# First full version of a two-block pre-norm graph network: sorted-edge running sum and max over 128 partitions, with gathers, one-hot degree counts, cross-partition carries and node-wise projections in four rounds

A Trainium2 kernel in raw Bass, reviewed for correctness before it was run.

## The reference

~~~python
import numpy as np
import jax
import jax.numpy as jnp
def _softmax(x, axis=-1):
    return jax.nn.softmax(x, axis=axis)
def _gelu(x):
    return jax.nn.gelu(x, approximate=True)
def _silu(x):
    return jax.nn.silu(x)
def _sigmoid(x):
    return jax.nn.sigmoid(x)
def _layernorm(x, axis=-1, eps=1e-05):
    m = jnp.mean(x, axis=axis, keepdims=True)
    v = jnp.var(x, axis=axis, keepdims=True)
    return (x - m) / jnp.sqrt(v + eps)
def _scatter_add(tgt, idx, src, axis=0):
    return tgt.at[idx].add(src)
def _segment_sum(src, seg, n):
    return jax.ops.segment_sum(src, seg, n)
kernel_name = 'mk_gnn_preln_d2_gnn_r8_b67702'
def setup_inputs(seed: int=0):
    np.random.seed(seed)
    _w = jnp.asarray
    def _rec_inputs():
        import jax
        import jax.numpy as jnp
        _gk = jax.random.key(seed)
        x = -0.0001006 + 1 * jax.random.normal(jax.random.fold_in(_gk, 1), (12500, 96), jnp.float32)
        src = jax.random.randint(jax.random.fold_in(_gk, 2), (200000,), 0, 12500, jnp.int32)
        dst = jax.random.randint(jax.random.fold_in(_gk, 3), (200000,), 0, 12500, jnp.int32)
        _o = jnp.argsort(dst, stable=True)
        src = src[_o]
        dst = dst[_o]
        edge_attr_32 = 0.000196303 + 1.00016 * jax.random.normal(jax.random.fold_in(_gk, 12), (200000, 32), jnp.float32)
        return (x, src, dst, edge_attr_32)
    x, src, dst, edge_attr_32 = _rec_inputs()
    def _L0_gnn_setup():
        import jax, jax.numpy as jnp
        import numpy as np
        N_NODES = 6250
        N_EDGES = 100000
        D_FEAT = 96
        L = 0.5
        key = jax.random.key(seed)
        k1, k2, k3 = jax.random.split(key, 3)
        h = jax.random.normal(k1, (N_NODES, D_FEAT), dtype=jnp.float32)
        src = jax.random.randint(k2, (N_EDGES,), 0, N_NODES, dtype=jnp.int64)
        dst = jax.random.randint(k3, (N_EDGES,), 0, N_NODES, dtype=jnp.int64)
        return {'h': h, 'src': src, 'dst': dst}
    _L0_gnn_all = _L0_gnn_setup()
    _L0_gnn_in = {k: v for k, v in _L0_gnn_all.items() if k in ()}
    del _L0_gnn_all
    def _L1_gnn_setup():
        import jax, jax.numpy as jnp
        import numpy as np
        N, E = (6250, 100000)
        DIN = DOUT = 96
        DE = 32
        def _egnn_conv(x, src, dst, edge_attr, W_msg, W_edge, W_root, b):
            msg = x[src] @ W_msg + edge_attr @ W_edge
            agg = jax.ops.segment_max(msg, dst, num_segments=x.shape[0])
            agg = jnp.where(jnp.isneginf(agg), 0.0, agg)
            return agg + x @ W_root + b
        key = jax.random.key(seed)
        ks = jax.random.split(key, 10)
        rn = lambda k, sh, sc: jax.random.normal(k, sh, jnp.float32) * sc
        return {'X': rn(ks[0], (N, DIN), 1.0), 'edge_index': jax.random.randint(ks[1], (2, E), 0, N, jnp.int32), 'edge_attr': rn(ks[2], (E, DE), 1.0), 'W1_msg': rn(ks[3], (DIN, DOUT), DIN ** (-0.5)), 'W1_edge': rn(ks[4], (DE, DOUT), DE ** (-0.5)), 'W1_root': rn(ks[5], (DIN, DOUT), DIN ** (-0.5)), 'b1': jnp.zeros((DOUT,), jnp.float32), 'W2_msg': rn(ks[6], (DOUT, DOUT), DOUT ** (-0.5)), 'W2_edge': rn(ks[7], (DE, DOUT), DE ** (-0.5)), 'W2_root': rn(ks[8], (DOUT, DOUT), DOUT ** (-0.5)), 'b2': jnp.zeros((DOUT,), jnp.float32)}
    _L1_gnn_all = _L1_gnn_setup()
    _L1_gnn_in = {k: v for k, v in _L1_gnn_all.items() if k in ('W1_msg', 'W1_edge', 'W1_root', 'b1', 'W2_msg', 'W2_edge', 'W2_root', 'b2')}
    del _L1_gnn_all
    return {'x': x, 'src': src, 'dst': dst, 'edge_attr_32': edge_attr_32, 'L1_gnn_W1_msg': _L1_gnn_in['W1_msg'], 'L1_gnn_W1_edge': _L1_gnn_in['W1_edge'], 'L1_gnn_W1_root': _L1_gnn_in['W1_root'], 'L1_gnn_b1': _L1_gnn_in['b1'], 'L1_gnn_W2_msg': _L1_gnn_in['W2_msg'], 'L1_gnn_W2_edge': _L1_gnn_in['W2_edge'], 'L1_gnn_W2_root': _L1_gnn_in['W2_root'], 'L1_gnn_b2': _L1_gnn_in['b2']}
def reference(x, src, dst, edge_attr_32, L1_gnn_W1_msg, L1_gnn_W1_edge, L1_gnn_W1_root, L1_gnn_b1, L1_gnn_W2_msg, L1_gnn_W2_edge, L1_gnn_W2_root, L1_gnn_b2):
    import jax
    import jax.numpy as jnp
    def _L0_gnn_ref(h, src, dst):
        import jax, jax.numpy as jnp
        import numpy as np
        N_NODES = 6250
        N_EDGES = 100000
        D_FEAT = 96
        L = 0.5
        N = h.shape[0]
        deg = jax.ops.segment_sum(jnp.ones_like(dst, dtype=h.dtype), dst, num_segments=N)
        inv_deg = (1.0 / jnp.maximum(deg, 1.0))[:, None]
        def mean_agg(x):
            msg_sum = jax.ops.segment_sum(x[src], dst, num_segments=N)
            return msg_sum * inv_deg
        neigh1 = mean_agg(h)
        neigh2 = mean_agg(neigh1)
        return L * neigh1 + (1.0 - L) * neigh2
    def _L1_gnn_ref(X, edge_index, edge_attr, W1_msg, W1_edge, W1_root, b1, W2_msg, W2_edge, W2_root, b2):
        import jax, jax.numpy as jnp
        import numpy as np
        N, E = (6250, 100000)
        DIN = DOUT = 96
        DE = 32
        def _egnn_conv(x, src, dst, edge_attr, W_msg, W_edge, W_root, b):
            msg = x[src] @ W_msg + edge_attr @ W_edge
            agg = jax.ops.segment_max(msg, dst, num_segments=x.shape[0])
            agg = jnp.where(jnp.isneginf(agg), 0.0, agg)
            return agg + x @ W_root + b
        src, dst = (edge_index[0], edge_index[1])
        c1 = jax.nn.leaky_relu(_egnn_conv(X, src, dst, edge_attr, W1_msg, W1_edge, W1_root, b1))
        c2 = jax.nn.leaky_relu(_egnn_conv(c1, src, dst, edge_attr, W2_msg, W2_edge, W2_root, b2))
        return c2
    edge_index = jnp.stack([src, dst])
    h = jnp.maximum(_layernorm(x, axis=-1), 0.0)
    x = x + _L0_gnn_ref(h, src, dst)
    h = jnp.maximum(_layernorm(x, axis=-1), 0.0)
    x = x + _L1_gnn_ref(h, edge_index, edge_attr_32, L1_gnn_W1_msg, L1_gnn_W1_edge, L1_gnn_W1_root, L1_gnn_b1, L1_gnn_W2_msg, L1_gnn_W2_edge, L1_gnn_W2_root, L1_gnn_b2)
    return x
_drawn_inputs = setup_inputs
def setup_inputs(seed=0):
    import zlib
    import numpy as np
    out = dict(_drawn_inputs(seed))
    spreads = {'L1_gnn_b1': (0.0, 0.308), 'L1_gnn_b2': (0.0, 0.31)}
    factors = {}
    for name, (base, spread) in spreads.items():
        noise = np.random.default_rng([zlib.crc32(name.encode()), seed]).standard_normal(out[name].shape)
        drawn = base * np.exp(spread * noise) if base else spread * noise
        out[name] = jnp.asarray(drawn.astype(out[name].dtype))
    for name, factor in factors.items():
        out[name] = (out[name] * factor).astype(out[name].dtype)
    return out
~~~

## The kernel

A first version; none has passed the check yet.

The kernel gives each partition a contiguous share of the destination-sorted edges. In each of four rounds it gathers source rows, keeps a segmented running sum (rounds 0 and 1) or running max (rounds 2 and 3) along the share, and stores it to DRAM. A transposed scan over the partition ends carries segments across partition borders, one row per partition is corrected, and each node then gathers the running row at its last edge. Layer norm, scaling, projections and leaky ReLU run on seven-tile chunks in two slots, with hand-placed semaphores between all five engines.

~~~python
from contextlib import ExitStack
import numpy as np
import concourse.bass as bass
from concourse import mybir
F32 = mybir.dt.float32
BF16 = mybir.dt.bfloat16
I32 = mybir.dt.int32
U32 = mybir.dt.uint32
ALU = mybir.AluOpType
ACT = mybir.ActivationFunctionType
P = 128
N, D = 12500, 96
E, DE = 200000, 32
COLS = E // P
REST = E - P * COLS
SHARE = COLS + 1
UNIT = 11
UNITS = COLS // UNIT
PAIRS = UNITS // 2
TILES = -(-N // P)
CHUNK = 7
CHUNKS = TILES // CHUNK
CPAIRS = CHUNKS // 2
FULL = N // TILES
LEFT = N - FULL * TILES
NPAD = P * TILES
BIG = float(np.finfo(np.float32).max)
EPS = 1e-5
SLOPE = 0.01
ROUNDS = 4
BANK = 512
MSG_COLS = (4, 4, 3)
TRICK = 12582912.0
PREP_META = 21
PREP_MAX = 39
DEG_ALL = 13
assert UNIT * UNITS == COLS and UNITS % 2 == 0 and CHUNK * CHUNKS == TILES and CHUNKS % 2 == 0
assert sum(MSG_COLS) == UNIT and REST == 64
def gnn(nc, x, src, dst, eat, eat_tail, wm1, we1, wr1, b1, wm2, we2, wr2, b2, out):
    with ExitStack() as ctx:
        def sb(name, shape, dt=F32):
            return ctx.enter_context(nc.sbuf_tensor(name, shape, dt))
        def sem(name):
            return ctx.enter_context(nc.semaphore(name))
        def sems(name, of, slots=0):
            one = (lambda n: [sem(f"{n}_slot{s}") for s in range(slots)]) if slots else sem
            return {k: one(f"{name}_{k}") for k in of}
        tables = [nc.dram_tensor(f"table{r}", (NPAD, D), F32).ap() for r in range(ROUNDS)]
        running = nc.dram_tensor("running", (E, D), F32).ap()
        src_sb = sb("src_sb", [P, SHARE], I32)
        dst_sb = sb("dst_sb", [P, SHARE], I32)
        dstf = sb("dstf", [P, SHARE])
        before_i = sb("before_i", [P, 1], I32)
        dst_hi = sb("dst_hi", [P, SHARE])
        scr = sb("scr", [P, SHARE])
        meta = sb("meta", [P, UNITS, 3, UNIT])
        meta_tail = sb("meta_tail", [P, 3])
        mflag = sb("mflag", [P, UNITS, UNIT])
        mflag_tail = sb("mflag_tail", [P, 1])
        idx_u = sb("idx_u", [P, 2, UNIT], U32)
        meta_u = sb("meta_u", [P, 2, 3, UNIT])
        rows_u = sb("rows_u", [P, 2, UNIT, D])
        run_u = sb("run_u", [P, 2, UNIT, D])
        hot_u = sb("hot_u", [P, 2, UNIT, P + TILES], BF16)
        eat_u = sb("eat_u", [DE, 2, UNIT, P])
        idx_t = sb("idx_t", [P, 1], U32)
        rows_t = sb("rows_t", [P, D])
        hot_t = sb("hot_t", [P, P + TILES], BF16)
        eat_t = sb("eat_t", [DE, REST])
        last = sb("last", [P, D])
        zero = sb("zero", [P, D])
        small = sb("small", [P, 16])
        pidx, pge, plen, pstart, same0, cnt, thru, mthru, msame0 = (small[:, k:k + 1] for k in range(9))
        before = small[:, 9:10]
        thrub = sb("thrub", [P, D])
        thrurow = sb("thrurow", [D, 2, P])
        carryT = sb("carryT", [D, P + 1])
        fix_idx = sb("fix_idx", [P, 1], U32)
        fix_in = sb("fix_in", [P, D])
        fix_out = sb("fix_out", [P, D])
        xs = sb("xs", [P, TILES * D])
        root = sb("root", [P, TILES * D])
        scale = sb("scale", [P, 3, TILES])
        deg = sb("deg", [P, TILES])
        ends = sb("ends", [P, TILES])
        onesT = sb("onesT", [P, TILES])
        end_idx = sb("end_idx", [P, TILES], U32)
        prefix = sb("prefix", [P, 1])
        nidx = sb("nidx", [P, 2, CHUNK], U32)
        nrows = sb("nrows", [P, 2, CHUNK, D])
        nout = sb("nout", [P, 2, CHUNK, D])
        hbuf = sb("hbuf", [P, 2, CHUNK, D])
        hT = sb("hT", [D + 1, 2, CHUNK * P])
        stats = sb("stats", [P, 2, CHUNK, 6])
        mv = sb("mv", [P, 2, CHUNK, 2])
        std = sb("std", [P, 2, CHUNK])
        rstd = sb("rstd", [P, 2, CHUNK])
        nbias = sb("nbias", [P, 2, CHUNK])
        eps = sb("eps", [P, 1])
        ident = sb("ident", [P, P])
        upper = sb("upper", [P, P])
        iota_b = sb("iota_b", [P, P], BF16)
        wcat = sb("wcat", [D + 1, 2, 2 * D])
        we = sb("we", [DE, 2, D])
        ps = ctx.enter_context(nc.psum_tensor("ps", [P, 8 * BANK], F32))
        HIST = 6 * BANK
        MISC = 7 * BANK
        CARRY = 5 * BANK
        OUTS = 2 * BANK
        rounds, convs, projected = range(ROUNDS), (2, 3), (1, 2)
        s_dst, s_src, s_w, s_tail = sem("dst_in"), sem("src_in"), sem("weights_in"), sem("tails_in")
        s_x = sems("x_in", range(CPAIRS))
        const, xpad = sem("constants_made"), sem("x_padding_made")
        pool_go, dve_go = sem("pool_goes_on"), sem("dve_goes_on")
        prep, dveinit = sem("prep_steps"), sem("dve_init")
        idx_ready, meta_ready = sems("idx_ready", rounds), sems("meta_ready", rounds)
        landed = sems("rows_landed", rounds, 2)
        eat_in = sems("edge_features_in", convs, 2)
        msg_ready, msg_added = sems("messages_ready", convs), sems("messages_added", convs)
        col_done = sems("column_reduced", rounds)
        stored = sems("running_stored", rounds, 2)
        tail_idx, tail_rows = sem("tail_idx_ready"), sems("tail_rows_landed", rounds)
        last_ready, last_stored = sems("last_ready", rounds), sems("last_stored", rounds)
        hot_ready, hot_used = sem("onehots_ready"), sem("onehots_used")
        deg_ready, deg_steps, total_ready = sem("degrees_ready"), sem("degree_steps"), sem("prefix_ready")
        thru_ready = sem("through_row_ready")
        lastT, scanned, carry = sems("lastT_ready", rounds), sems("carry_scanned", rounds), sems("carry_ready", rounds)
        fix_got, fix_made, fixed = sems("fix_row_landed", rounds), sems("fix_made", rounds), sems("row_fixed", rounds)
        nidx_ready, nlanded = sems("node_idx_ready", rounds), sems("node_rows_landed", rounds, 2)
        rows_added, scaled = sems("rows_added", rounds), sem("rows_scaled")
        stats_done, aggr_done, std_done = (sems(n, (0, 1)) for n in ("stats_done", "aggr_done", "std_done"))
        rstd_done, nbias_done, normed = (sems(n, (0, 1)) for n in ("rstd_done", "nbias_done", "normed"))
        act_done = sems("leaky_done", convs)
        ht_ps, ht_sb = sems("transposed", projected), sems("transposes_copied", projected)
        prod, out_sb = sems("products_ready", projected), sems("table_rows_ready", projected)
        root_sb = sems("root_ready", projected)
        out_ready = sem("output_ready")
        tstored = sems("table_stored", rounds, 2)
        out_stored = sem("output_stored")
        def shares(flat, width=1):
            a, b = flat[0:REST * SHARE * width], flat[REST * SHARE * width:E * width]
            return (a.rearrange("(p k) -> p k", p=REST), b.rearrange("(p k) -> p k", p=P - REST))
        run_flat = running.rearrange("e d -> (e d)")
        run_lo, run_hi = shares(run_flat, D)
        def table_view(t):
            return t.rearrange("(p t) d -> p (t d)", p=P)
        block = ctx.enter_context(nc.Block())
        @block.sync
        def _(sp):
            lo, hi = shares(dst)
            sp.dma_start(dst_sb[0:REST, :], lo).then_inc(s_dst, 16)
            sp.dma_start(dst_sb[REST:P, 0:COLS], hi).then_inc(s_dst, 16)
            lo = dst[SHARE - 1:SHARE - 1 + SHARE * (REST - 1)].rearrange("(p k) -> p k", k=SHARE)[:, 0:1]
            sp.wait_ge(dveinit, 1)
            sp.dma_start(before_i[1:REST, :], lo, allow_slow_non_contiguous=True).then_inc(s_dst, 16)
            base = REST * SHARE - 1
            hi = dst[base:base + COLS * (P - REST)].rearrange("(p k) -> p k", k=COLS)[:, 0:1]
            sp.dma_start(before_i[REST:P, :], hi, allow_slow_non_contiguous=True).then_inc(s_dst, 16)
            xv = x[0:FULL * TILES, :].rearrange("(p t) d -> p (t d)", t=TILES)
            sp.wait_ge(xpad, 1)
            W = 2 * CHUNK * D
            for g in range(CPAIRS):
                sp.dma_start(xs[0:112, g * W:(g + 1) * W], xv[0:112, g * W:(g + 1) * W]).then_inc(s_x[g], 16)
                sp.dma_start(xs[112:FULL, g * W:(g + 1) * W], xv[112:FULL, g * W:(g + 1) * W]).then_inc(s_x[g], 16)
                if g == 0:
                    xl = x[FULL * TILES:N, :].rearrange("(p t) d -> p (t d)", p=1)
                    sp.dma_start(xs[FULL:P, 0:LEFT * D], xl).then_inc(s_x[g], 16)
            for q in range(CHUNKS):
                sp.wait_ge(normed[0], q + 1)
                sp.dma_start(table_view(tables[0])[:, q * CHUNK * D:(q + 1) * CHUNK * D],
                             hbuf[:, q % 2].rearrange("p t d -> p (t d)")).then_inc(tstored[0][q % 2], 16)
            for r in range(ROUNDS):
                def pair(i):
                    for s in range(2):
                        sp.wait_ge(col_done[r], i * (2 * UNIT) + UNIT * (s + 1))
                        at = bass.ds((i * 2 + s) * (UNIT * D), UNIT * D)
                        sp.dma_start(run_lo[:, at], run_u[0:REST, s].rearrange("p k d -> p (k d)")
                                     ).then_inc(stored[r][s], 16)
                        sp.dma_start(run_hi[:, at], run_u[REST:P, s].rearrange("p k d -> p (k d)")
                                     ).then_inc(stored[r][s], 16)
                with sp.Fori(0, PAIRS) as i:
                    pair(i)
                sp.wait_ge(last_ready[r], 2)
                sp.dma_start(run_lo[:, COLS * D:SHARE * D], last[0:REST, :]).then_inc(last_stored[r], 16)
                if r < ROUNDS - 1:
                    done = scaled if r == 0 else out_sb[r]
                    with sp.Fori(0, CPAIRS) as i:
                        for s in range(2):
                            sp.wait_ge(done, i * 2 + (s + 1))
                            sp.dma_start(table_view(tables[r + 1])[:, bass.ds((i * 2 + s) * (CHUNK * D), CHUNK * D)],
                                         nout[:, s].rearrange("p t d -> p (t d)")).then_inc(tstored[r + 1][s], 16)
                else:
                    ov = out[0:FULL * TILES, :].rearrange("(p t) d -> p (t d)", t=TILES)
                    with sp.Fori(0, CHUNKS) as q:
                        sp.wait_ge(out_ready, q + 1)
                        at = bass.ds(q * (CHUNK * D), CHUNK * D)
                        sp.dma_start(ov[0:112, at], xs[0:112, at]).then_inc(out_stored, 16)
                        sp.dma_start(ov[112:FULL, at], xs[112:FULL, at]).then_inc(out_stored, 16)
                    sp.dma_start(out[FULL * TILES:N, :].rearrange("(p t) d -> p (t d)", p=1),
                                 xs[FULL:P, 0:LEFT * D]).then_inc(out_stored, 16)
                    sp.wait_ge(out_stored, 16 * (2 * CHUNKS + 1))
        @block.gpsimd
        def _(pool):
            pool.memset(ident[:], 0.0).then_inc(const, 1)
            pool.memset(upper[:], 1.0).then_inc(const, 1)
            pool.wait_ge(const, 2)
            pool.affine_select(out=ident[:], in_=ident[:], compare_op=ALU.not_equal, fill=1.0, base=0,
                               pattern=[[-1, P]], channel_multiplier=1).then_inc(const, 1)
            pool.affine_select(out=upper[:], in_=upper[:], compare_op=ALU.is_gt, fill=0.0, base=0,
                               pattern=[[1, P]], channel_multiplier=-1).then_inc(const, 1)
            pool.iota(iota_b[:], pattern=[[1, P]], base=0, channel_multiplier=0,
                      allow_small_or_imprecise_dtypes=True).then_inc(const, 1)
            pool.iota(pidx, pattern=[[0, 1]], base=0, channel_multiplier=1,
                      allow_small_or_imprecise_dtypes=True).then_inc(const, 1)
            def gather(to, table, idx):
                return pool.indirect_dma_start(to, None, table[:, :], bass.IndirectOffsetOnAxis(idx, 0))
            for r in range(ROUNDS):
                for s in range(2):
                    pool.wait_ge(tstored[r][s], 16 * CPAIRS)
                def pair(i, first):
                    for s in range(2):
                        pool.wait_ge(idx_ready[r], i * 2 + (s + 1))
                        if not first:
                            pool.wait_ge(col_done[r], i * (2 * UNIT) + UNIT * (s + 1) - 2 * UNIT)
                        pool.sem_inc(pool_go, 1)
                        for c in range(UNIT):
                            gather(rows_u[:, s, c, :], tables[r], idx_u[:, s, c:c + 1]).then_inc(landed[r][s], 16)
                pair(0, True)
                with pool.Fori(1, PAIRS) as i:
                    pair(i, False)
                if r == 0:
                    pool.wait_ge(tail_idx, 1)
                else:
                    pool.wait_ge(last_ready[r - 1], 2)
                gather(rows_t[0:REST, :], tables[r], idx_t[0:REST, :]).then_inc(tail_rows[r], 16)
                for s in range(2):
                    pool.wait_ge(stored[r][s], 32 * PAIRS)
                pool.wait_ge(last_stored[r], 16)
                gather(fix_in[:, :], running, fix_idx[:, :]).then_inc(fix_got[r], 16)
                pool.wait_ge(fix_made[r], 1)
                pool.indirect_dma_start(running[:, :], bass.IndirectOffsetOnAxis(fix_idx[:, :], 0),
                                        fix_out[:, :], None).then_inc(fixed[r], 16)
                pool.wait_ge(fixed[r], 16)
                def npair(i, first):
                    for s in range(2):
                        pool.wait_ge(nidx_ready[r], i * 2 + (s + 1))
                        if not first:
                            if r < 2:
                                pool.wait_ge(rows_added[r], i * (2 * CHUNK) + CHUNK * (s + 1) - 2 * CHUNK)
                            else:
                                pool.wait_ge(act_done[r], i * 2 + (s + 1) - 2)
                            if r == 0:
                                pool.wait_ge(scaled, i * 2 + (s + 1) - 2)
                        pool.sem_inc(pool_go, 1)
                        for j in range(CHUNK):
                            gather(nrows[:, s, j, :], running, nidx[:, s, j:j + 1]).then_inc(nlanded[r][s], 16)
                npair(0, True)
                with pool.Fori(1, CPAIRS) as i:
                    npair(i, False)
        @block.scalar
        def _(act):
            lo, hi = shares(src)
            act.dma_start(src_sb[0:REST, :], lo).then_inc(s_src, 16)
            act.dma_start(src_sb[REST:P, 0:COLS], hi).then_inc(s_src, 16)
            act.wait_ge(dveinit, 2)
            for k, (wm, wr, b, wed) in enumerate(((wm1, wr1, b1, we1), (wm2, wr2, b2, we2))):
                act.dma_start(wcat[0:D, k, 0:D], wm).then_inc(s_w, 16)
                act.dma_start(wcat[0:D, k, D:2 * D], wr).then_inc(s_w, 16)
                act.dma_start(wcat[D:D + 1, k, D:2 * D], b.rearrange("(a d) -> a d", a=1)).then_inc(s_w, 16)
                act.dma_start(we[:, k, :], wed).then_inc(s_w, 16)
            act.dma_start(eat_t[:, :], eat_tail).then_inc(s_tail, 16)
            act.wait_ge(s_src, 32)
            act.copy(idx_t[0:REST, :], src_sb[0:REST, COLS:SHARE]).then_inc(tail_idx, 1)
            def norm(k, q, s, first):
                act.wait_ge(aggr_done[k], q * CHUNK + CHUNK)
                if not first:
                    act.wait_ge(rstd_done[k], q - 1)
                act.activation(std[:, s], mv[:, s, :, 1], ACT.Sqrt, bias=eps[:, 0:1]).then_inc(std_done[k], 1)
                act.wait_ge(nbias_done[k], q + 1)
                if not first:
                    if k == 0:
                        act.wait_ge(tstored[0][s], (q // 2) * 16)
                    else:
                        act.wait_ge(ht_ps[1], q - 1)
                for j in range(CHUNK):
                    if k == 0:
                        at = xs[:, q * CHUNK * D + j * D:q * CHUNK * D + (j + 1) * D]
                    else:
                        at = xs[:, bass.ds(q * (CHUNK * D) + j * D, D)]
                    i = act.activation(hbuf[:, s, j, :], at, ACT.Relu, bias=nbias[:, s, j:j + 1],
                                       scale=rstd[:, s, j:j + 1])
                i.then_inc(normed[k], 1)
            for q in range(CHUNKS):
                norm(0, q, q % 2, q < 2)
            for r in range(ROUNDS):
                def stage(i, first):
                    for s in range(2):
                        if not first:
                            act.wait_ge(landed[r][s], i * (16 * UNIT))
                        act.copy(idx_u[:, s, :], src_sb[:, bass.ds((i * 2 + s) * UNIT, UNIT)]).then_inc(idx_ready[r], 1)
                        if not first:
                            act.wait_ge(col_done[r], i * (2 * UNIT) + UNIT * (s + 1) - 2 * UNIT)
                        if r == 0:
                            if first and s == 0:
                                act.wait_ge(prep, PREP_META)
                            act.copy(meta_u[:, s].rearrange("p a k -> p (a k)"),
                                     meta.rearrange("p u a k -> p (u a k)")[:, bass.ds((i * 2 + s) * (3 * UNIT), 3 * UNIT)]
                                     ).then_inc(meta_ready[r], 1)
                        else:
                            if r == 2 and first and s == 0:
                                act.wait_ge(prep, PREP_MAX)
                            flags = meta[:, bass.ds(i * 2 + s, 1), 0, :] if r == 1 else mflag[:, bass.ds(i * 2 + s, 1), :]
                            act.copy(meta_u[:, s, 0:1, :], flags).then_inc(meta_ready[r], 1)
                        if r >= 2:
                            if not first:
                                act.wait_ge(msg_ready[r], i * 2 + (s + 1) - 2)
                            act.dma_start(eat_u[:, s].rearrange("f k p -> f (k p)"),
                                          eat[:, bass.ds((i * 2 + s) * (UNIT * P), UNIT * P)]).then_inc(eat_in[r][s], 16)
                stage(0, True)
                with act.Fori(1, PAIRS) as i:
                    stage(i, False)
                def nstage(q, s):
                    act.copy(nidx[:, s, :], end_idx[:, bass.ds(q * CHUNK, CHUNK)]).then_inc(nidx_ready[r], 1)
                def node(i, first, more):
                    for s in range(2):
                        q = i * 2 + s
                        act.wait_ge(nlanded[r][s], i * (16 * CHUNK) + 16 * CHUNK)
                        if more:
                            nstage(q + 2, s)
                        if r == 0:
                            if not first:
                                act.wait_ge(tstored[1][s], i * 16)
                            for j in range(CHUNK):
                                m = act.activation(nout[:, s, j, :], nrows[:, s, j, :], ACT.Copy,
                                                   scale=scale[:, 0, bass.ds(q * CHUNK + j, 1)])
                            m.then_inc(scaled, 1)
                        if r == 1:
                            norm(1, q, s, first)
                        if r in (1, 2):
                            act.wait_ge(ht_ps[r], q + 1)
                            act.copy(hT[0:D, s, :], ps[0:D, 0:CHUNK * P]).then_inc(ht_sb[r], 1)
                            act.wait_ge(prod[r], q + 1)
                            if not first:
                                act.wait_ge(tstored[r + 1][s], i * 16)
                            pv = ps[:, OUTS:OUTS + CHUNK * 256].rearrange("p (t c) -> p t c", t=CHUNK)
                            act.copy(nout[:, s], pv[:, :, 0:D]).then_inc(out_sb[r], 1)
                            if r == 2:
                                act.wait_ge(rows_added[2], q * CHUNK + CHUNK)
                            act.copy(root[:, bass.ds(q * (CHUNK * D), CHUNK * D)].rearrange("p (t d) -> p t d", t=CHUNK),
                                     pv[:, :, D:2 * D]).then_inc(root_sb[r], 1)
                if r == 0:
                    act.wait_ge(deg_steps, DEG_ALL)
                nstage(0, 0)
                nstage(1, 1)
                node(0, True, True)
                with act.Fori(1, CPAIRS - 1) as i:
                    node(i, False, True)
                node(CPAIRS - 1, False, False)
        @block.tensor
        def _(pe):
            pe.wait_ge(const, 6)
            def hist(i, first):
                for s in range(2):
                    pe.wait_ge(hot_ready, i * (4 * UNIT) + 2 * UNIT * (s + 1))
                    for c in range(UNIT):
                        m = pe.matmul(ps[:, HIST:HIST + TILES], hot_u[:, s, c, 0:P], hot_u[:, s, c, P:P + TILES],
                                      start=(first and s == 0 and c == 0), stop=False, skip_group_check=True)
                    m.then_inc(hot_used, 1)
            hist(0, True)
            with pe.Fori(1, PAIRS) as i:
                hist(i, False)
            pe.wait_ge(hot_ready, 4 * UNIT * PAIRS + 2)
            pe.matmul(ps[:, HIST:HIST + TILES], hot_t[0:REST, 0:P], hot_t[0:REST, P:P + TILES],
                      start=False, stop=True, skip_group_check=True).then_inc(deg_ready, 1)
            pe.wait_ge(deg_steps, 2)
            pe.matmul(ps[:, MISC + 256:MISC + 257], upper[:, :], ends[:, TILES - 1:TILES],
                      start=True, stop=True).then_inc(total_ready, 1)
            pe.wait_ge(prep, PREP_MAX)
            pe.matmul(ps[0:D, MISC + 384:MISC + 384 + P], thrub[:, :], ident[:, :],
                      start=True, stop=True).then_inc(thru_ready, 1)
            for r in range(ROUNDS):
                if r >= 2:
                    k = r - 2
                    if r == 2:
                        pe.wait_ge(s_tail, 16)
                    def messages(i, first):
                        for s in range(2):
                            pe.wait_ge(eat_in[r][s], i * 16 + 16)
                            if not first:
                                pe.wait_ge(msg_added[r], i * (2 * 3) + 3 * (s + 1) - 6)
                            c = 0
                            for b, n in enumerate(MSG_COLS):
                                for j in range(n):
                                    at = (3 * s + b) * BANK + j * D
                                    m = pe.matmul(ps[:, at:at + D], eat_u[:, s, c, :], we[:, k, :],
                                                  start=True, stop=True)
                                    c += 1
                            m.then_inc(msg_ready[r], 1)
                    pe.wait_ge(root_sb[r - 1] if r == 2 else root_sb[2], CHUNKS)
                    messages(0, True)
                    with pe.Fori(1, PAIRS) as i:
                        messages(i, False)
                    pe.wait_ge(msg_added[r], 3 * UNITS)
                    pe.matmul(ps[0:REST, 0:D], eat_t[:, :], we[:, k, :], start=True, stop=True).then_inc(msg_ready[r], 1)
                pe.wait_ge(last_ready[r], 2)
                pe.transpose(ps[0:D, CARRY:CARRY + P], last[:, :], ident[:, :]).then_inc(lastT[r], 1)
                pe.wait_ge(scanned[r], 1)
                pe.transpose(ps[:, CARRY + P:CARRY + P + D], carryT[:, 0:P], ident[0:D, 0:D]).then_inc(carry[r], 1)
                if r in (1, 2):
                    k = r - 1
                    ready = normed[1] if r == 1 else act_done[2]
                    if r == 1:
                        pe.wait_ge(s_w, 16 * 8)
                    def products(i, first):
                        for s in range(2):
                            q = i * 2 + s
                            pe.wait_ge(ready, q + 1)
                            if not (first and s == 0):
                                pe.wait_ge(ht_sb[r], q)
                            for j in range(CHUNK):
                                m = pe.transpose(ps[0:D, j * P:(j + 1) * P], hbuf[:, s, j, :], ident[:, :])
                            m.then_inc(ht_ps[r], 1)
                            pe.wait_ge(ht_sb[r], q + 1)
                            if not (first and s == 0):
                                pe.wait_ge(root_sb[r], q)
                            for j in range(CHUNK):
                                m = pe.matmul(ps[:, OUTS + 256 * j:OUTS + 256 * j + 2 * D],
                                              hT[:, s, j * P:(j + 1) * P], wcat[:, k, :], start=True, stop=True)
                            m.then_inc(prod[r], 1)
                    products(0, True)
                    with pe.Fori(1, CPAIRS) as i:
                        products(i, False)
        @block.vector
        def _(dve):
            steps = [0]
            def step(ins):
                steps[0] += 1
                ins.then_inc(prep, 1)
                dve.wait_ge(prep, steps[0])
            dve.memset(before_i[:], -1).then_inc(dveinit, 1)
            dve.memset(wcat[:], 0.0).then_inc(dveinit, 1)
            dve.memset(xs[FULL // 32 * 32:P, LEFT * D:], 0.0).then_inc(xpad, 1)
            step(dve.memset(eps[:], EPS))
            step(dve.memset(hT[D:D + 1], 1.0))
            step(dve.memset(zero[:], 0.0))
            step(dve.memset(onesT[:], 1.0))
            step(dve.memset(carryT[:, 0:1], 0.0))
            step(dve.memset(dstf[:], -1.0))
            dve.wait_ge(s_dst, 64)
            dve.wait_ge(const, 6)
            step(dve.tensor_copy(dstf[:, 0:COLS], dst_sb[:, 0:COLS]))
            step(dve.tensor_copy(dstf[0:REST, COLS:], dst_sb[0:REST, COLS:]))
            step(dve.tensor_copy(before, before_i[:]))
            flat = meta[:, :, 0, :]
            step(dve.tensor_tensor(scr[:, 1:], dstf[:, 1:], dstf[:, 0:COLS], ALU.is_equal))
            step(dve.memset(scr[:, 0:1], 0.0))
            step(dve.tensor_copy(flat, scr[:, 0:COLS].rearrange("p (u k) -> p u k", k=UNIT)))
            step(dve.tensor_copy(meta_tail[:, 0:1], scr[:, COLS:]))
            step(dve.tensor_scalar(scr[:], dstf[:], -(TILES - 1) / 2, 1.0 / TILES, ALU.add, ALU.mult))
            step(dve.tensor_scalar(scr[:], scr[:], TRICK, None, ALU.add))
            step(dve.tensor_scalar(dst_hi[:], scr[:], -TRICK, None, ALU.add))
            step(dve.scalar_tensor_tensor(scr[:], dst_hi[:], -float(TILES), dstf[:], ALU.mult, ALU.add))
            step(dve.tensor_copy(meta[:, :, 1, :], scr[:, 0:COLS].rearrange("p (u k) -> p u k", k=UNIT)))
            step(dve.tensor_copy(meta_tail[:, 1:2], scr[:, COLS:]))
            step(dve.tensor_copy(meta[:, :, 2, :], dst_hi[:, 0:COLS].rearrange("p (u k) -> p u k", k=UNIT)))
            step(dve.tensor_copy(meta_tail[:, 2:3], dst_hi[:, COLS:]))
            assert steps[0] == PREP_META
            def stats_of(k, q, s, first):
                if not first:
                    dve.wait_ge(nbias_done[k], q - 1)
                    dve.wait_ge(std_done[k], q - 1)
                dve.sem_inc(dve_go, 1)
                for j in range(CHUNK):
                    if k == 0:
                        at = xs[:, q * CHUNK * D + j * D:q * CHUNK * D + (j + 1) * D]
                    else:
                        at = xs[:, bass.ds(q * (CHUNK * D) + j * D, D)]
                    dve.bn_stats(stats[:, s, j, :], at).then_inc(stats_done[k], 1)
                for j in range(CHUNK):
                    dve.wait_ge(stats_done[k], q * CHUNK + j + 1)
                    dve.sem_inc(dve_go, 1)
                    dve.bn_aggr(mv[:, s, j, :], stats[:, s, j, :]).then_inc(aggr_done[k], 1)
            def invert(k, q, s, first):
                dve.wait_ge(std_done[k], q + 1)
                if not first:
                    dve.wait_ge(normed[k], q - 1)
                dve.reciprocal(rstd[:, s], std[:, s]).then_inc(rstd_done[k], 1)
                dve.wait_ge(rstd_done[k], q + 1)
                dve.scalar_tensor_tensor(nbias[:, s], mv[:, s, :, 0], -1.0, rstd[:, s], ALU.mult,
                                         ALU.mult).then_inc(nbias_done[k], 1)
            for q in range(CHUNKS):
                if q % 2 == 0:
                    dve.wait_ge(s_x[q // 2], 48 if q == 0 else 32)
                stats_of(0, q, q % 2, q < 2)
                invert(0, q, q % 2, q < 2)
            step(dve.tensor_tensor(same0, dstf[:, 0:1], before, ALU.is_equal))
            step(dve.tensor_scalar(scr[:], dstf[:], dstf[:, 0:1], None, ALU.is_equal))
            step(dve.reduce_sum(cnt, scr[:], mybir.AxisListType.X))
            step(dve.tensor_scalar(pge, pidx, float(REST), None, ALU.is_ge))
            step(dve.tensor_scalar(plen, pge, -1.0, float(SHARE), ALU.mult, ALU.add))
            step(dve.tensor_scalar(pstart, pidx, float(REST), None, ALU.min))
            step(dve.scalar_tensor_tensor(pstart, pidx, float(COLS), pstart, ALU.mult, ALU.add))
            step(dve.scalar_tensor_tensor(pstart, cnt, -1.0, pstart, ALU.add, ALU.add))
            step(dve.tensor_copy(fix_idx[:], pstart))
            step(dve.tensor_tensor(thru, cnt, plen, ALU.is_equal))
            step(dve.tensor_tensor(thru, thru, same0, ALU.mult))
            step(dve.tensor_scalar(thrub[:], zero[:], thru, None, ALU.add))
            for a, b in ((mflag, meta[:, :, 0, :]), (mflag_tail, meta_tail[:, 0:1]), (msame0, same0)):
                a = a if a is msame0 else a[:]
                step(dve.tensor_scalar(a, b, 2.0, -1.0, ALU.mult, ALU.add))
                step(dve.tensor_scalar(a, a, BIG, None, ALU.mult))
            assert steps[0] == PREP_MAX
            for r in range(ROUNDS):
                op0, op1 = (ALU.mult, ALU.add) if r < 2 else (ALU.min, ALU.max)
                def pair(i, first):
                    for s in range(2):
                        dve.wait_ge(meta_ready[r], i * 2 + (s + 1))
                        if r == 0:
                            if not first:
                                dve.wait_ge(hot_used, i * 2 + (s + 1) - 2)
                            for c in range(UNIT):
                                dve.tensor_scalar(hot_u[:, s, c, 0:P], iota_b[:, :], meta_u[:, s, 2, c:c + 1],
                                                  None, ALU.is_equal).then_inc(hot_ready, 1)
                                dve.tensor_scalar(hot_u[:, s, c, P:P + TILES], iota_b[:, 0:TILES],
                                                  meta_u[:, s, 1, c:c + 1], None, ALU.is_equal).then_inc(hot_ready, 1)
                        dve.wait_ge(landed[r][s], i * (16 * UNIT) + 16 * UNIT)
                        if r >= 2:
                            dve.wait_ge(msg_ready[r], i * 2 + (s + 1))
                            c = 0
                            for b, n in enumerate(MSG_COLS):
                                at = (3 * s + b) * BANK
                                rows = rows_u[:, s, c:c + n, :].rearrange("p k d -> p (k d)")
                                dve.tensor_tensor(rows, rows, ps[:, at:at + n * D], ALU.add).then_inc(msg_added[r], 1)
                                c += n
                            dve.wait_ge(msg_added[r], i * 6 + 3 * (s + 1))
                        if not first:
                            dve.wait_ge(stored[r][s], i * 32)
                        for c in range(UNIT):
                            if first and s == 0 and c == 0:
                                prev = zero[:, :]
                            else:
                                prev = run_u[:, s, c - 1, :] if c else run_u[:, 1 - s, UNIT - 1, :]
                                dve.wait_ge(col_done[r], i * (2 * UNIT) + (UNIT * s + c))
                            dve.scalar_tensor_tensor(run_u[:, s, c, :], prev, meta_u[:, s, 0, c:c + 1],
                                                     rows_u[:, s, c, :], op0, op1).then_inc(col_done[r], 1)
                pair(0, True)
                with dve.Fori(1, PAIRS) as i:
                    pair(i, False)
                if r == 0:
                    dve.tensor_scalar(hot_t[:, 0:P], iota_b[:, :], meta_tail[:, 2:3], None,
                                      ALU.is_equal).then_inc(hot_ready, 1)
                    dve.tensor_scalar(hot_t[:, P:P + TILES], iota_b[:, 0:TILES], meta_tail[:, 1:2], None,
                                      ALU.is_equal).then_inc(hot_ready, 1)
                dve.wait_ge(col_done[r], COLS)
                if r >= 1:
                    dve.wait_ge(lastT[r - 1], 1)
                    dve.wait_ge(last_stored[r - 1], 16)
                dve.tensor_copy(last[REST:P, :], run_u[REST:P, 1, UNIT - 1, :]).then_inc(last_ready[r], 1)
                dve.wait_ge(tail_rows[r], 16)
                if r >= 2:
                    dve.wait_ge(msg_ready[r], UNITS + 1)
                    dve.tensor_tensor(rows_t[0:REST, :], rows_t[0:REST, :], ps[0:REST, 0:D],
                                      ALU.add).then_inc(msg_added[r], 1)
                    dve.wait_ge(msg_added[r], 3 * UNITS + 1)
                flag = meta_tail[0:REST, 0:1] if r < 2 else mflag_tail[0:REST, :]
                dve.scalar_tensor_tensor(last[0:REST, :], run_u[0:REST, 1, UNIT - 1, :], flag, rows_t[0:REST, :],
                                         op0, op1).then_inc(last_ready[r], 1)
                if r == 0:
                    dve.wait_ge(deg_ready, 1)
                    dve.tensor_copy(deg[:], ps[:, HIST:HIST + TILES]).then_inc(deg_steps, 1)
                    dve.wait_ge(deg_steps, 1)
                    dve.tensor_tensor_scan(ends[:], onesT[:], deg[:], 0.0, ALU.mult, ALU.add).then_inc(deg_steps, 1)
                    dve.tensor_scalar(scale[:, 0, :], deg[:], 1.0, None, ALU.max).then_inc(deg_steps, 1)
                    dve.tensor_scalar(scale[:, 2, :], deg[:], 1.0, None, ALU.min).then_inc(deg_steps, 1)
                    dve.wait_ge(deg_steps, 4)
                    dve.reciprocal(scale[:, 1, :], scale[:, 0, :]).then_inc(deg_steps, 1)
                    dve.wait_ge(total_ready, 1)
                    dve.wait_ge(thru_ready, 1)
                    dve.tensor_copy(prefix[:], ps[:, MISC + 256:MISC + 257]).then_inc(deg_steps, 1)
                    dve.wait_ge(deg_steps, 6)
                    dve.tensor_tensor(scale[:, 0, :], scale[:, 1, :], scale[:, 2, :], ALU.mult).then_inc(deg_steps, 1)
                    dve.tensor_scalar(ends[:], ends[:], prefix[:, 0:1], -1.0, ALU.add, ALU.add).then_inc(deg_steps, 1)
                    dve.wait_ge(deg_steps, 8)
                    dve.tensor_scalar(scale[:, 1, :], scale[:, 0, :], 0.5, None, ALU.mult).then_inc(deg_steps, 1)
                    dve.tensor_scalar(end_idx[:], ends[:], 0.0, None, ALU.max).then_inc(deg_steps, 1)
                    dve.tensor_copy(thrurow[:, 0, :], ps[0:D, MISC + 384:MISC + 384 + P]).then_inc(deg_steps, 1)
                    dve.wait_ge(deg_steps, 11)
                    dve.tensor_scalar(thrurow[:, 1, :], thrurow[:, 0, :], 2.0, -1.0, ALU.mult, ALU.add).then_inc(deg_steps, 1)
                    dve.wait_ge(deg_steps, 12)
                    dve.tensor_scalar(thrurow[:, 1, :], thrurow[:, 1, :], BIG, None, ALU.mult).then_inc(deg_steps, 1)
                    dve.wait_ge(deg_steps, DEG_ALL)
                dve.wait_ge(lastT[r], 1)
                if r >= 1:
                    dve.wait_ge(carry[r - 1], 1)
                dve.tensor_tensor_scan(carryT[:, 1:P + 1], thrurow[:, r // 2, :], ps[0:D, CARRY:CARRY + P], 0.0,
                                       op0, op1).then_inc(scanned[r], 1)
                dve.wait_ge(carry[r], 1)
                dve.wait_ge(fix_got[r], 16)
                dve.scalar_tensor_tensor(fix_out[:], ps[:, CARRY + P:CARRY + P + D], same0 if r < 2 else msame0,
                                         fix_in[:], op0, op1).then_inc(fix_made[r], 1)
                def node(i, first):
                    for s in range(2):
                        q = i * 2 + s
                        here = bass.ds(q * (CHUNK * D), CHUNK * D)
                        dve.wait_ge(nlanded[r][s], i * (16 * CHUNK) + 16 * CHUNK)
                        if r < 2:
                            for j in range(CHUNK):
                                at = xs[:, bass.ds(q * (CHUNK * D) + j * D, D)]
                                dve.scalar_tensor_tensor(at, nrows[:, s, j, :], scale[:, 1, bass.ds(q * CHUNK + j, 1)],
                                                         at, ALU.mult, ALU.add).then_inc(rows_added[r], 1)
                            if r == 1:
                                dve.wait_ge(rows_added[r], q * CHUNK + CHUNK)
                                stats_of(1, q, s, first)
                                invert(1, q, s, first)
                        else:
                            if r == 3:
                                dve.wait_ge(root_sb[2], q + 1)
                            elif first and s == 0:
                                dve.wait_ge(root_sb[1], CHUNKS)
                            for j in range(CHUNK):
                                dve.scalar_tensor_tensor(nrows[:, s, j, :], nrows[:, s, j, :],
                                                         scale[:, 2, bass.ds(q * CHUNK + j, 1)],
                                                         root[:, bass.ds(q * (CHUNK * D) + j * D, D)],
                                                         ALU.mult, ALU.add).then_inc(rows_added[r], 1)
                            dve.wait_ge(rows_added[r], q * CHUNK + CHUNK)
                            if r == 2 and not first:
                                dve.wait_ge(ht_ps[2], q - 1)
                            v = nrows[:, s].rearrange("p t d -> p (t d)")
                            h = hbuf[:, s].rearrange("p t d -> p (t d)")
                            if r == 3 and not first:
                                dve.wait_ge(out_ready, q - 1)
                            m = dve.scalar_tensor_tensor(h, v, SLOPE, v, ALU.mult, ALU.max)
                            m.then_inc(act_done[r], 1)
                            if r == 3:
                                dve.wait_ge(act_done[3], q + 1)
                                dve.tensor_tensor(xs[:, here], xs[:, here], h, ALU.add).then_inc(out_ready, 1)
                node(0, True)
                with dve.Fori(1, CPAIRS) as i:
                    node(i, False)
_INS = ["x", "src", "dst", "eat", "eat_tail", "W1_msg", "W1_edge", "W1_root", "b1",
        "W2_msg", "W2_edge", "W2_root", "b2"]
def kernel(x, src, dst, edge_attr_32, L1_gnn_W1_msg, L1_gnn_W1_edge, L1_gnn_W1_root, L1_gnn_b1,
           L1_gnn_W2_msg, L1_gnn_W2_edge, L1_gnn_W2_root, L1_gnn_b2):
    import concourse.bacc as bacc
    from concourse.bass_utils import run_bass_kernel_spmd as run
    ea = np.ascontiguousarray(edge_attr_32)
    lo = ea[:REST * SHARE].reshape(REST, SHARE, DE).transpose(2, 1, 0)
    hi = ea[REST * SHARE:].reshape(P - REST, COLS, DE).transpose(2, 1, 0)
    eat = np.concatenate([lo[:, :COLS], hi], axis=2).reshape(DE, COLS * P)
    eat_tail = np.ascontiguousarray(lo[:, COLS])
    values = [x, src, dst, eat, eat_tail, L1_gnn_W1_msg, L1_gnn_W1_edge, L1_gnn_W1_root, L1_gnn_b1,
              L1_gnn_W2_msg, L1_gnn_W2_edge, L1_gnn_W2_root, L1_gnn_b2]
    nc = bacc.Bacc("TRN2", target_bir_lowering=False, num_devices=1)
    arrays, args = {}, []
    for name, value in zip(_INS, values):
        a = np.ascontiguousarray(value)
        arrays[f"in_{name}"] = a
        args.append(nc.dram_tensor(f"in_{name}", a.shape, mybir.dt.from_np(a.dtype), kind="ExternalInput").ap())
    args.append(nc.dram_tensor("out_0", (N, D), F32, kind="ExternalOutput").ap())
    gnn(nc, *args)
    r = run(nc, [arrays], core_ids=[0])
    return r.results[0]["out_0"]
~~~

## The check

The check is the build for the chip, then a run in the instruction-level simulator with its race detector on. The run must end, and the outputs must be finite and agree with the reference within bounds. The ways it can end:

A. it passes
B. a data race: two accesses to the same memory (SBUF, PSUM or DRAM) that nothing orders, a PSUM bank conflict among them
C. a semaphore race: a wait that different increments can meet, or an increment or clear that is not ordered with a wait and can change what the wait sees
D. deadlock or hang: instructions wait on each other for ever, whether the build finds the cycle, the simulator stops, or the run times out
E. NaN or inf turns up in an output or on the way
F. wrong values: finite, but they differ from the reference by more than the check allows
G. a read of memory that was never written or still holds another tile's data, or an access out of bounds
H. the build refuses the kernel: no space, an operand or instruction that the hardware rules do not allow, or a check of the builder such as low-precision accumulation
I. the chip stops the program with an error

## The review, before the run

**Sizes.** COLS=1562, REST=64, SHARE=1563, UNITS=142, PAIRS=71, TILES=98, CHUNKS=14, FULL=127, LEFT=54. SBUF adds up to about 205,000 bytes per partition. The Trainium skill's SBUF page gives about 208 KiB usable, so it fits. There are about 147 semaphores of the 256 on the core, of which some are reserved.

**Counts.** The prep steps come to 21 and 39, and `deg_steps` to 13, as the constants say. `hot_ready` ends at 44·71+2=3126, `msg_ready` at 143 and `msg_added` at 427. `tstored` reaches 16·7=112 per slot. Each of these matches its wait.

**DMA semaphores in flight.** `landed[r][s]` gains 176 per unit. The next unit in a slot needs `idx_ready` and the earlier `col_done`, so a wait at `i*176+176` needs every gather issued so far. `stored` (32 per trip), `nlanded` (112), `eat_in` (16) and `tstored` behave the same way. No partial count can satisfy a wait.

**Reuse of slots.**
- `idx_u` is rewritten after `landed`, and `meta_u` after `col_done`.
- `rows_u` is gathered again after `col_done`, and `run_u` is rewritten after `stored`.
- `eat_u` is reloaded after `msg_ready`, and `hbuf` after `ht_ps`, `tstored` or `out_ready`.
- `nrows` waits on `rows_added` plus `scaled`, or on `act_done`.
- `root` in round 2 waits on `rows_added[2]` for the same chunk.
- `last` waits on `lastT` and `last_stored`, and `carryT` on `carry[r - 1]`.

**DRAM.** Round r+1 stores to `running` only after its own gathers land. Those follow a full `tstored[r+1]`, hence all node gathers of round r. The correction is ordered `stored`, `fix_got`, `fix_made`, `fixed`. Its indices are unique, one per partition.

**PSUM.**
- Messages use banks 0–2 and 3–5 by slot. The histogram has bank 6 to itself, and MISC is bank 7.
- OUTS runs from column 1024 to 2816, so its j=6 block overlaps CARRY at 2560. Products begin only after node gathers that follow `fix_made`, so the carry has been read.
- The next round's messages wait for `root_sb` at 14.
- A `start` clears a whole bank's written bits in the 32-partition quadrants that its output touches. Only the histogram accumulates across matmuls, and nothing else starts a group in its bank.

**Same-engine reads.** Close vector dependencies wait on `prep`, `col_done`, `msg_added`, `rows_added`, `stats_done`, `std_done`, `rstd_done`, `act_done` or `deg_steps`. The last two chunks of `xs` from round 0 have no direct `rows_added[0]` wait. Later in-order vector increments that the engine does wait for cover them.

**Values.** Rounding (dst−48.5)/98 stays within 0.495 of the right integer, so the high/low split is exact. End rows are the inclusive scan plus the strict-upper prefix minus one, clamped at 0, with maximum 199999. Empty nodes are multiplied by min(deg,1)=0. The ±BIG flags pass only through copies, min and max. `last` and `carryT` stay ordinary finite numbers, so the PE transposes see no extremes. Carry into partition 0 is blocked because `before_i[0]` is −1. Two half-weighted means enter `xs` before the second norm, as in the reference.

**Uninitialised memory.** `dst_sb[64:, COLS]` and `src_sb[64:, COLS]` are never read. `xs[127, 54*96:]` is zeroed before the loads. `wcat` is zeroed, so its message half has no bias row. `hT[D]` holds ones.

**Deadlock.** The carry loop (vector scan, PE transpose, pool correction) has no cycle. `nstage(q + 2, s)` stops at 13. The scalar, PE and vector waits in rounds 1 and 2 all refer to chunk q or q−2.

**Least trust.** The pointer scalars addressed at run time, `scale[:, 0, bass.ds(q * CHUNK + j, 1)]` and its siblings, deserve the least trust. The edge loop copies its scalars to static places first, while the node loop does not. `bn_stats` on a dynamic `xs` slice is the next builder risk. Nothing visible forbids either.

Chances: A 57%, B 10%, C 4%, D 5%, E 2%, F 5%, G 3%, H 13%, I 1%.

Forecast: A

## The result

The version passed the check.

## Why

The pass shows that the program was accepted, ended, and gave finite values within bounds. The reasons below come from reading the code; every slip named is not run.

**Semaphores on gathers.** Eleven gathers share `landed[r][s]`, 176 per unit. The vector engine waits for `i * (16 * UNIT) + 16 * UNIT`, which is everything issued so far in that slot. The next unit's gathers need `idx_ready`, and the scalar engine gives it only after `act.wait_ge(landed[r][s], i * (16 * UNIT))`. One semaphore for both slots would have let gathers of the other slot fill the count.

**Running-row chain.** Each column after the round's first reads the row just written by the same engine. `dve.wait_ge(col_done[r], i * (2 * UNIT) + (UNIT * s + c))` equals the number of earlier columns exactly, so it waits for the last of them. The Trainium skill's page "VectorE: DVE Perf Modes" says that the pipeline drain does not make such a read safe. A count one lower would have left the read unordered.

**PSUM banks.**
- Messages sit at `(3 * s + b) * BANK`, so one slot is added from banks 0–2 while the other is written in banks 3–5. `msg_added` guards reuse.
- In the projections, transposes fill columns 0–895 (banks 0–1) and products start at bank 2. In round 2 the next transposes may therefore run while the scalar engine copies products out.
- Products are single-buffered. `pe.wait_ge(root_sb[r], q)` holds them until the second of the two copies is done.
- Bank 7 takes two matmuls, and the vector engine waits for both `total_ready` and `thru_ready` before reading. Without the second wait, its read of the prefix could meet the write of the through row.
- The block at j=6 and CARRY both begin at column 2560. Products follow node gathers, which follow `fix_made`, the last reader of CARRY.

**DRAM correction.** The pool waits for `stored` at 32·71 in both slots and for `last_stored`. It then gathers, waits for `fix_made`, scatters, and waits for `fixed` before the first node gather. Without the wait on `fixed`, node gathers would race with the scatter.

**Reuse between rounds.** First trips skip their slot waits, so the earlier round must be closed elsewhere. `tstored[r][s]` at 112 closes the stores into the table and with them `nout` (`hbuf` for r=0). The waits on `nlanded` close `nidx`. The tail gather waits for `last_ready[r - 1]` at 2 before refilling `rows_t`.

**Values.** The correction row is the last edge of the partition's first segment, `pidx·COLS + min(pidx, REST) + cnt − 1`, and `cnt` is at least 1. A segment that spans a whole partition is carried on by `thru`. Partition 0 keeps `before_i` at −1, so no carry enters it. The max rounds use min with ±BIG and then max, which keeps every value finite. Empty nodes read some written row and multiply it by 0.

**Not settled.** No run leaves a part out, so which waits are strictly needed is unknown. Nothing waits on `pool_go` or `dve_go`, and nothing shown says whether the pass depends on them. The numerical margin is not shown.

## On a chip

For the scalar engine's `ACT.Sqrt` on silicon, the Trainium skill's page "ScalarE: Activation LUTs" gives its table a loose error budget of 65536 ULP and advises checking it empirically, although it measured at most 58 ULP on inputs from 1 to 2. Speed on a chip, and behaviour under real DMA timing, are supported by nothing shown.

## The review in hindsight

The forecast was right. Its most useful step was to pair some first writes, those to `running`, to the product region over CARRY and to the message banks, with the event that closes the earlier use, such as a full `tstored` and the chain through `fix_made`. Its list of slots gives mostly the waits inside one loop, and does not trace the first trips of several tiles. Working out that j=6 of OUTS overlaps CARRY, and then finding the order that makes the overlap safe, was the strongest single check.

One sentence is wrong, though harmless: "The scalar, PE and vector waits in rounds 1 and 2 all refer to chunk q or q−2." The tensor engine's `pe.wait_ge(ht_sb[r], q)` and `pe.wait_ge(root_sb[r], q)` refer to chunk q−1, because the transposes and products each have one PSUM region. No cycle follows: the scalar engine finishes chunk q−1 without needing anything from chunk q.

The review also dealt with bank 7 too briefly. It noted that only the histogram accumulates, but did not quote the pair of waits that keeps the vector read apart from the second matmul.

The place it trusted least, per-partition scalars with run-time offsets, and `bn_stats` on a dynamic slice were accepted by the build, and the outputs that depend on them stayed within bounds in the simulator.

## What to carry to other kernels

In a kernel with hand-placed semaphores and a peeled first trip, check for every double-buffered tile which event of the previous round stands in for the waits that the first trip skips. Where several DMAs share a semaphore, confirm that the wait equals everything issued so far and that nothing more can be issued before all of that has landed. Where PSUM regions overlap or share a bank, follow the chain from the last reader to the next writer, as with CARRY here, and also look for two engines in one bank at once and for a `start` that clears another group's written bits.
